# A change to a kernel

A Trainium2 kernel in raw Bass. Each change is traced through the code before it is run; then its result is given, and at the end why.

## The inputs

From the reference program:

~~~python
kernel_name = 'mk_xattn_ffn_d1_seqx_r8_d9cb2f'
~~~

The reference program's inputs, by name, type and shape:

~~~text
x: float32 [16, 128, 256]
ctx_2048: float32 [16, 128, 256]
mask_BxS2_ff1: float32 [16, 128]
L0_xattn_Wq: float32 [256, 256]
L0_xattn_bq: float32 [256]
L0_xattn_Wk: float32 [256, 256]
L0_xattn_bk: float32 [256]
L0_xattn_Wv: float32 [256, 256]
L0_xattn_bv: float32 [256]
L0_xattn_Wqf: float32 [64, 16]
L0_xattn_Wkf: float32 [64, 16]
L0_xattn_Wo: float32 [256, 256]
L0_xattn_bo: float32 [256]
L0_ffn_gate_w: float32 [256, 8]
L0_ffn_w1: float32 [8, 256, 896]
L0_ffn_w2: float32 [8, 896, 256]
L0_ffn_w3: float32 [8, 256, 896]
~~~

## The kernel

This version passes the check below. Parts that the changes do not touch are left out, as marked.

~~~python
from contextlib import ExitStack
import concourse.bass as bass
from concourse import mybir
P = 128
T, D = 2048, 256
NT = T // P
KD = D // P
NH, HD, FD = 16, 16, 64
HALF = NH * FD // KD
PAIRS = NH // 2
AUG = HD + 1
E, M = 8, 896
MB = M // P
MC = M // 2
# ... lines 15 to 20 stand in the diff
W13, W2 = KD * M, MB * D
WALL = 2 * W13 + W2
PIECE = 2 * WALL // (NT - 4)
# ... lines 24 to 28 left out
U32 = mybir.dt.uint32
ALU = mybir.AluOpType
ACT = mybir.ActivationFunctionType
AX = mybir.AxisListType
def build(nc, x, ctx, maskT, wqT, bq, wkT, bk, wvT, bv, bdq, bdk, woT, bo, gate, w1, w2, w3, out):
    bucket = nc.dram_tensor("bucket", [PAD_AT + P, ROW], F32, kind="Internal").ap()
    with ExitStack() as stack:
        def sb(name, shape, dt=F32):
            return stack.enter_context(nc.sbuf_tensor(name, shape, dt))
        def sem(name):
            return stack.enter_context(nc.semaphore(name))
        bank = [stack.enter_context(nc.psum_tensor(f"bank{i}", [P, 512], F32)) for i in range(8)]
# ... lines 41 to 44 left out
        ones = sb("ones", [P, P], BF16)
        before = sb("before", [P, P], BF16)
        expert_no = sb("expert_no", [P, E])
        expert_base = sb("expert_base", [P, E])
        token_id = sb("token_id", [P, NT], U32)
        minus_half = sb("minus_half", [P, NT])
# ... lines 51 to 56 stand in the diff
        mask_s = sb("mask_s", [P, NT])
        x_all = sb("x_all", [P, NT * D])
        c_in = sb("c_in", [P, D])
        stats = sb("stats", [P, NT, 6])
        mv = sb("mv", [P, NT, 2])
# ... lines 62 to 75 stand in the diff
        mv2 = sb("mv2", [P, 2])
        rs2 = sb("rs2", [P, 5])
        xn2 = sb("xn2", [P, D])
        rows = sb("rows", [P, 2, ROW])
        x2T = sb("x2T", [P, KD, P])
        neg_max = sb("neg_max", [P, 1])
        ex = sb("ex", [P, E])
        ex_sum = sb("ex_sum", [P, 1])
        inv_sum = sb("inv_sum", [P, 1])
        prob = sb("prob", [P, E])
        best = sb("best", [P, 8])
        best_i = sb("best_i", [P, 8], U32)
        best_f = sb("best_f", [P, 2])
        top_sum = sb("top_sum", [P, 1])
        inv_top = sb("inv_top", [P, 1])
        pick = sb("pick", [P, 2, E])
        chosen = sb("chosen", [P, E], BF16)
        counted = sb("counted", [P, E], BF16)
        slot_of = sb("slot_of", [P, E])
        picked = sb("picked", [P, 2, E])
        slot_f = sb("slot_f", [P, 2])
        slot = sb("slot", [P, 2], U32)
# ... lines 98 to 109 left out
        tab_count = sb("tab_count", [1, E], I32)
        active = sb("active", [1, ROUNDS])
        used = sb("used", [1, 2])
# ... lines 113 to 131 stand in the diff
        kv_done, kv_ready, qkv_done = sem("kv_done"), sem("kv_ready"), sem("qkv_done")
        den_step, att_ready = sem("den_step"), sem("att_ready")
        attT_done, attT_ready, proj_done = sem("attT_done"), sem("attT_ready"), sem("proj_done")
        xb_ready, x2_ready, x2_stored = sem("xb_ready"), sem("x2_ready"), sem("x2_stored")
        stats2_ready, mv2_ready, rs2_step = sem("stats2_ready"), sem("mv2_ready"), sem("rs2_step")
        xn2_ready, rows_ready = sem("xn2_ready"), sem("rows_ready")
        x2T_done, x2T_ready, logits_done = sem("x2T_done"), sem("x2T_ready"), sem("logits_done")
        max_ready, exp_ready, top_step, chosen_ready = sem("max_ready"), sem("exp_ready"), sem("top_step"), sem("chosen_ready")
        rank_done, slot_step, slot_ready, scattered = sem("rank_done"), sem("slot_step"), sem("slot_ready"), sem("scattered")
        counts_done, list_step, list_ready, pads_stored = sem("counts_done"), sem("list_step"), sem("list_ready"), sem("pads_stored")
        pad0_stored = sem("pad0_stored")
        gate_pass = sem("gate_pass")
        x_in_loaded = [sem(f"x_in_loaded{i}") for i in range(4)]
        xT_done, x_hi_ready, x_lo_ready = sem("xT_done"), sem("x_hi_ready"), sem("x_lo_ready")
        h_done, silu_ready, g_ready = sem("h_done"), sem("silu_ready"), sem("g_ready")
        gT_done, g_hi_ready, g_lo_ready = sem("gT_done"), sem("g_hi_ready"), sem("g_lo_ready")
        y_done, y_ready, y_added, meta_ready = sem("y_done"), sem("y_ready"), sem("y_added"), sem("meta_ready")
        def settle(eng):
            eng.sem_inc(gate_pass, 1)
        def steps_of_attention(eng, step, between=None):
            step(0)
            if between:
                between()
            step(1)
            step(2)
            with eng.Fori(3, NT - 3) as s:
                step(s)
            for s in range(NT - 3, NT + 3):
                step(s)
        def live(s, ahead):
            return not isinstance(s, int) or 0 <= s + ahead < NT
        def piece_of(s):
            return s - 2 if not isinstance(s, int) or 2 <= s < NT - 2 else None
# ... lines 165 to 172 left out
        def tile_live(t, ahead):
            return not isinstance(t, int) or t + ahead >= 0
        def tiles_used(eng):
            return eng.value_load(tab_used[0:1, 0:1], min_val=0, max_val=4 * ROUNDS - SURE) + SURE
        def weight_rows(e):
            return (
                (0, W13, w1[e].rearrange("(k p) m -> p k m", p=P), M),
                (W13, W13, w3[e].rearrange("(k p) m -> p k m", p=P), M),
                (2 * W13, W2, w2[e].rearrange("(k p) m -> p k m", p=P), D),
            )
# ... lines 183 to 217 stand in the diff
                    sp.dma_start(c_in[:], ctx[bass.ds((s + 1) * P, P), :]).then_inc(c_loaded, 16)
# ... lines 219 to 224 stand in the diff
                n = sp.value_load(tab_count[0:1, e:e + 1], min_val=0, max_val=T)
                done = pad0_stored if e == 0 else pads_stored
                sp.dma_start(bucket[bass.ds(n + e * CAP, P), :], pad_rows[:]).then_inc(done, 16)
            for e in range(2, E):
                sp.wait_ge(expert_ready, max(2, e - 1))
                load_expert(e)
                sp.wait_ge(raw_loaded[e % 2], 48 * (e // 2 + 1))
                sp.sem_inc(raw_ready, 1)
        @block.gpsimd
        def _(pool):
            pool.memset(pad_rows[:], 0.0).then_inc(zeroed, 1)
            pool.memset(ident[:], 0.0).then_inc(zeroed, 1)
            pool.memset(before[:], 0.0).then_inc(zeroed, 1)
# ... lines 238 to 255 left out
            def inverse_root(r, var, half, step_sem, done):
                pool.tensor_scalar(r[0], var, EPS, None, ALU.add).then_inc(step_sem, 1)
                pool.wait_ge(step_sem, done + 1)
                pool.tensor_tensor(r[1], r[0], half, ALU.pow).then_inc(step_sem, 1)
                pool.wait_ge(step_sem, done + 2)
                pool.tensor_tensor(r[2], r[1], r[1], ALU.mult).then_inc(step_sem, 1)
                pool.wait_ge(step_sem, done + 3)
                pool.tensor_tensor(r[3], r[2], r[0], ALU.mult).then_inc(step_sem, 1)
                pool.wait_ge(step_sem, done + 4)
                settle(pool)
                pool.tensor_scalar(r[2], r[3], -0.5, 1.5, ALU.mult, ALU.add).then_inc(step_sem, 1)
                pool.wait_ge(step_sem, done + 5)
                pool.tensor_tensor(r[4], r[1], r[2], ALU.mult).then_inc(step_sem, 1)
            def inverse_roots(a, b, done):
                pool.wait_ge(mv_ready, b)
                settle(pool)
                inverse_root([rs1[:, i, a:b] for i in range(5)], mv[:, a:b, 1], minus_half[:, a:b], rs1_step, done)
# ... lines 273 to 278 stand in the diff
                    pool.wait_ge(slot_ready, s - 2)
                    settle(pool)
# ... lines 281 to 302 stand in the diff
            def add(t, v):
                pool.wait_ge(y_ready, t + 1)
                if tile_live(t, -1):
                    pool.wait_ge(y_added, 16 * t)
                settle(pool)
                pool.indirect_dma_start(out=out, out_offset=bass.IndirectOffsetOnAxis(ap=meta[:, v, 0:1].bitcast(U32), axis=0),
                                        in_=y[:, v, :], in_offset=None, compute_op=ALU.add).then_inc(y_added, 16)
# ... lines 310 to 330 left out
        def _(pe):
            def transposes(s):
                pe.wait_ge(xn_ready, s + 1)
                pe.wait_ge(c_loaded, 16 * (s + 1))
                for i, src in enumerate((xn, c_in)):
                    for k in range(KD):
                        last = nc.tensor.transpose(bank[4][:, (KD * i + k) * P:(KD * i + k + 1) * P],
                                                   src[:, k * P:(k + 1) * P], ident[:])
                last.then_inc(tr_done, 1)
            def project(b, w, at, done):
                for h in range(KD):
                    for k in range(KD):
                        last = nc.tensor.matmul(bank[b][:, h * P:(h + 1) * P], w[:, k, h * P:(h + 1) * P],
                                                xcT[:, at + k, :], start=(k == 0), stop=(k == KD - 1))
                last.then_inc(done, 1)
            def query_features(h):
                for j in range(HALF // P):
# ... lines 348 to 394 stand in the diff
                        pe.wait_ge(exp_ready, s - 1)
                    for k in range(KD):
                        last = nc.tensor.transpose(bank[7][:, k * P:(k + 1) * P],
# ... lines 398 to 431 stand in the diff
            pe.wait_ge(list_ready, 6)
            def x_transposes(t, u):
                pe.wait_ge(x_in_loaded[u], 16 * (t // 4 + 1))
                for k in range(KD):
                    last = nc.tensor.transpose(bank[7][:, k * P:(k + 1) * P], x_in[:, u, k * P:(k + 1) * P], ident[:])
                last.then_inc(xT_done, 1)
            def slot_at(t):
                e = pe.value_load(tab_expert[0:1, bass.ds(t, 1)], min_val=0, max_val=E - 1)
# ... lines 440 to 467 left out
            def mix(t, u):
# ... lines 469 to 472 left out
                for k in range(MB):
                    if k in (0, MC // P):
                        pe.wait_ge(g_ready, 2 * t + (1 if k == 0 else 2))
                    b, at = (4, k) if k < 4 else (5, k - 4)
                    last = nc.tensor.transpose(bank[b][:, at * P:(at + 1) * P], g[:, k * P:(k + 1) * P], ident[:])
                    if k in (3, MB - 1):
                        last.then_inc(gT_done, 1)
            x_transposes(0, 0)
            rounds_of_mixture(pe, mix)
            output(tiles_used(pe) - 1)
        @block.scalar
# ... lines 484 to 490 stand in the diff
                    last = nc.scalar.activation(dst[:, h, :], bank[b][:, h * P:(h + 1) * P], ACT.Identity,
                                                bias=bias[:, h:h + 1])
# ... lines 493 to 532 stand in the diff
                at = act.value_load(tab_row[0:1, bass.ds(t, 1)], min_val=0, max_val=PAD_AT)
                if tile_live(t, -4):
                    act.wait_ge(meta_ready, t - 3)
                act.dma_start(x_in[:, u, :], bucket[bass.ds(at, P), :]).then_inc(x_in_loaded[u], 16)
            def evacuate_x(t):
                act.wait_ge(xT_done, t + 1)
                nc.scalar.copy(x_hi[:].rearrange("p k n -> p (k n)"), bank[7][:, 0:D]).then_inc(x_hi_ready, 1)
# ... lines 540 to 557 left out
            act.wait_ge(scattered, 32 * NT)
# ... lines 559 to 569 left out
            settle(act)
        @block.vector
# ... lines 572 to 579 stand in the diff
                    nc.vector.bn_aggr(mv[:, n, :], stats[:, n, :]).then_inc(mv_ready, 1)
            def normalise(s):
                nc.vector.tensor_scalar(xn[:], x_all[:, bass.ds(s * D, D)], mv[:, bass.ds(s, 1), 0:1].rearrange("p a b -> p (a b)"),
# ... lines 583 to 671 stand in the diff
                        dve.wait_ge(x2_stored, 16 * s)
                    nc.vector.tensor_tensor(x2[:], bank[3][:, 0:D], xb[:], ALU.add).then_inc(x2_ready, 1)
                    dve.wait_ge(x2_ready, s)
                    nc.vector.bn_stats(stats2[:], x2[:]).then_inc(stats2_ready, 1)
# ... lines 676 to 687 stand in the diff
                ins.then_inc(list_step, 1)
                dve.wait_ge(list_step, done[0])
            def wide(a):
                return a.rearrange("a (o e) -> a o e", o=1).to_broadcast([1, TILES, E])
# ... lines 692 to 694 left out
            link(nc.vector.tensor_tensor(more[:], n_row[:].rearrange("a (e o) -> a e o", o=1).to_broadcast([1, E, NT]),
# ... lines 696 to 723 left out
            def split_x(t, u):
# ... lines 725 to 729 left out
                nc.vector.tensor_copy(meta[:, u, :].bitcast(U32), x_in[:, u, D:ROW].bitcast(U32)).then_inc(meta_ready, 1)
            def mix(t, u):
                for c in range(2):
                    dve.wait_ge(silu_ready, 2 * t + (c + 1))
                    nc.vector.tensor_tensor(g[:, c * MC:(c + 1) * MC], bank[2 + c][:, 0:MC], silu[:, c, :],
                                            ALU.mult).then_inc(g_ready, 1)
                split_x(t + 1, (u + 1) % 4)
                for i, (b, n) in enumerate(((4, 4), (5, MB - 4))):
                    dve.wait_ge(g_hi_ready, 2 * t + (i + 1))
                    last = nc.vector.tensor_tensor(g_lo[:, 4 * i:4 * i + n, :].rearrange("p k n -> p (k n)"),
                                                   bank[b][:, 0:n * P],
                                                   g_hi[:, 4 * i:4 * i + n, :].rearrange("p k n -> p (k n)").bitcast(F32),
                                                   ALU.subtract)
                last.then_inc(g_lo_ready, 1)
                if tile_live(t, -1):
                    first = dve.value_load(tab_first[0:1, bass.ds(t, 1)], min_val=0, max_val=1)
                    with dve.If(first):
                        e = dve.value_load(tab_expert[0:1, bass.ds(t, 1)], min_val=1, max_val=E - 2)
                        dve.wait_ge(y_done, t)
                        dve.wait_ge(raw_ready, e + 2)
                        settle(dve)
                        at = dve.snap(((e + 1) % 2) * WALL)
                        for i in range(3):
                            high_piece(at + i * W13, W13)
            split_x(0, 0)
            rounds_of_mixture(dve, mix)
def kernel(**inputs):
# ... lines 757 to 759 left out
    def block_diagonal(w):
        wide = np.zeros((P, HALF), w.dtype)
# ... lines 762 to 781 left out
~~~

## The check

Each version is built for the chip and then run in the instruction-level simulator with its race detector on. The run must end, and the outputs must be finite and agree with the reference within bounds. A version can fail by a data race, a semaphore race, a deadlock, NaN or inf, wrong values, a read of memory that it has not written, or a refusal by the build. The simulator fills memory that was never written with NaN and refuses most reads of bytes that still belong to an earlier tile.

## Change 1, to the kernel above

~~~diff
--- before.py
+++ after.py
@@ -15,6 +15,7 @@
 ROW = D + 2
 CAP = T + P
 PAD_AT = E * CAP
+X_CUT = (0, 3, 7, 11, NT)
 SURE = 2 * T // P
 ROUNDS = SURE // 4 + E // 4
 TILES = 4 * ROUNDS + 2
@@ -51,6 +52,9 @@
         pad_rows = sb("pad_rows", [P, ROW])
         wq_s, wk_s, wv_s, wo_s = (sb(n, [P, KD, D]) for n in ("wq_s", "wk_s", "wv_s", "wo_s"))
         bdq_s, bdk_s = sb("bdq_s", [P, HALF]), sb("bdk_s", [P, HALF])
+        wide_halves = sb("wide_halves", [P, 4, KD, D], F32R)
+        wv_hi, wv_lo, wo_hi, wo_lo = (wide_halves[:, i] for i in range(4))
+        bdk_hi, bdk_lo = sb("bdk_hi", [P, HALF], F32R), sb("bdk_lo", [P, HALF], F32R)
         bq_s, bk_s = sb("bq_s", [P, KD]), sb("bk_s", [P, KD])
         bv_s, bo_s = sb("bv_s", [P, D]), sb("bo_s", [P, D])
         gate_s = sb("gate_s", [P, KD, E])
@@ -62,14 +66,16 @@
         rs1 = sb("rs1", [P, 5, NT])
         xn = sb("xn", [P, D])
         xcT = sb("xcT", [P, 2 * KD, P])
-        qT, kT = sb("qT", [P, KD, P]), sb("kT", [P, KD, P])
+        c_hi, c_lo = sb("c_hi", [P, KD, P], F32R), sb("c_lo", [P, KD, P], F32R)
+        qT = sb("qT", [P, KD, P])
+        kT_hi, kT_lo = sb("kT_hi", [P, KD, P], F32R), sb("kT_lo", [P, KD, P], F32R)
         v_aug = sb("v_aug", [P, NH, AUG])
         qf, kf = sb("qf", [P, NH * FD]), sb("kf", [P, NH * FD])
         kv = sb("kv", [P, PAIRS, 2 * AUG])
         den = sb("den", [P, NH])
         rden = sb("rden", [P, NH])
         att = sb("att", [P, NH, HD])
-        attT = sb("attT", [P, KD, P])
+        attT_hi, attT_lo = sb("attT_hi", [P, KD, P], F32R), sb("attT_lo", [P, KD, P], F32R)
         xb = sb("xb", [P, D])
         x2 = sb("x2", [P, D])
         stats2 = sb("stats2", [P, 6])
@@ -113,19 +119,23 @@
         tab_active = sb("tab_active", [1, ROUNDS], I32)
         tab_used = sb("tab_used", [1, 1], I32)
         meta = sb("meta", [P, 4, 2])
-        x_hi, x_lo = sb("x_hi", [P, KD, P], F32R), sb("x_lo", [P, KD, P], F32R)
-        g_hi, g_lo = sb("g_hi", [P, MB, P], F32R), sb("g_lo", [P, MB, P], F32R)
+        x_hi, x_lo = c_hi, c_lo
+        halves = wide_halves[:].rearrange("p i k d -> p (i k d)")
+        g_hi = halves[:, 0:M].rearrange("p (k n) -> p k n", n=P)
+        g_lo = halves[:, M:2 * M].rearrange("p (k n) -> p k n", n=P)
         y = x_all[:, 0:4 * D].rearrange("p (u d) -> p u d", u=4)
         silu = x_all[:, 4 * D:4 * D + M].rearrange("p (c m) -> p c m", c=2)
         g = x_all[:, 4 * D + M:4 * D + 2 * M]
         x_in = x_all[:, 4 * D + 2 * M:4 * D + 2 * M + 4 * ROW].rearrange("p (u d) -> p u d", u=4)
         x_loaded = [sem(f"x_loaded{i}") for i in range(4)]
-        att_w_loaded, out_w_loaded, c_loaded = sem("att_w_loaded"), sem("out_w_loaded"), sem("c_loaded")
+        kv_w_loaded, att_w_loaded, out_w_loaded, c_loaded = sem("kv_w_loaded"), sem("att_w_loaded"), sem("out_w_loaded"), sem("c_loaded")
+        att_halves, out_halves, c_hi_ready, c_lo_ready = sem("att_halves"), sem("out_halves"), sem("c_hi_ready"), sem("c_lo_ready")
+        kT_lo_ready, attT_lo_ready = sem("kT_lo_ready"), sem("attT_lo_ready")
         raw_loaded = [sem("raw_loaded0"), sem("raw_loaded1")]
         raw_ready, hi_ready, expert_ready = sem("raw_ready"), sem("hi_ready"), sem("expert_ready")
         consts_ready, zeroed = sem("consts_ready"), sem("zeroed")
         stats_ready, mv_ready, rs1_step, xn_ready = sem("stats_ready"), sem("mv_ready"), sem("rs1_step"), sem("xn_ready")
-        tr_done, xcT_ready = sem("tr_done"), sem("xcT_ready")
+        tr_done = sem("tr_done")
         k_done, q_done, v_done = sem("k_done"), sem("q_done"), sem("v_done")
         kT_ready, qT_ready, v_ready = sem("kT_ready"), sem("qT_ready"), sem("v_ready")
         kf_done, qf_done, kf_ready, qf_ready = sem("kf_done"), sem("qf_done"), sem("kf_ready"), sem("qf_ready")
@@ -183,35 +193,21 @@
         block = stack.enter_context(nc.Block())
         @block.sync
         def _(sp):
-            def load_expert(e):
-                for at, n, src, width in weight_rows(e):
+            def load_expert(e, parts=slice(0, 3)):
+                for at, n, src, width in weight_rows(e)[parts]:
                     dst = raw[:, (e % 2) * WALL + at:(e % 2) * WALL + at + n]
                     sp.dma_start(dst.rearrange("p (k m) -> p k m", m=width), src).then_inc(raw_loaded[e % 2], 16)
-            for i in range(4):
-                w = NT // 4 * D
-                src = x[i * (T // 4):(i + 1) * (T // 4), :].rearrange("(n p) d -> p n d", p=P)
-                sp.dma_start(x_all[:, i * w:(i + 1) * w].rearrange("p (n d) -> p n d", d=D), src).then_inc(x_loaded[i], 16)
+            for i, (a, b) in enumerate(zip(X_CUT, X_CUT[1:])):
+                src = x[a * P:b * P, :].rearrange("(n p) d -> p n d", p=P)
+                sp.dma_start(x_all[:, a * D:b * D].rearrange("p (n d) -> p n d", d=D), src).then_inc(x_loaded[i], 16)
                 if i == 0:
                     sp.dma_start(c_in[:], ctx[0:P, :]).then_inc(c_loaded, 16)
-                    for dst, src in ((wk_s, wkT), (wq_s, wqT), (wv_s, wvT)):
-                        sp.dma_start(dst[:], src.rearrange("(k p) n -> p k n", p=P)).then_inc(att_w_loaded, 16)
-                    for dst, src in ((bk_s, bk), (bq_s, bq)):
-                        sp.dma_start(dst[:], src).then_inc(att_w_loaded, 16)
-                    sp.dma_start(bv_s[:], bv.to_broadcast([P, D])).then_inc(att_w_loaded, 16)
-                    sp.dma_start(mask_s[:], maskT).then_inc(att_w_loaded, 16)
-                    for dst, src in ((bdk_s, bdk), (bdq_s, bdq)):
-                        sp.dma_start(dst[:], src).then_inc(att_w_loaded, 16)
             sp.dma_start(wo_s[:], woT.rearrange("(k p) n -> p k n", p=P)).then_inc(out_w_loaded, 16)
             sp.dma_start(gate_s[:], gate.rearrange("(k p) n -> p k n", p=P)).then_inc(out_w_loaded, 16)
             sp.dma_start(bo_s[:], bo.to_broadcast([P, D])).then_inc(out_w_loaded, 16)
-            load_expert(0)
-            load_expert(1)
             sp.wait_ge(consts_ready, 1)
             sp.dma_start(out[T:T + P, :], pad_rows[:, 0:D]).then_inc(x2_stored, 16)
             sp.dma_start(bucket[PAD_AT:PAD_AT + P, :], pad_rows[:]).then_inc(pads_stored, 16)
-            for e in range(2):
-                sp.wait_ge(raw_loaded[e], 48)
-                sp.sem_inc(raw_ready, 1)
             def step(s):
                 if live(s, 1):
                     sp.wait_ge(tr_done, s + 1)
@@ -219,6 +215,14 @@
                 if live(s, -1):
                     sp.wait_ge(x2_ready, s)
                     sp.dma_start(out[bass.ds((s - 1) * P, P), :], x2[:]).then_inc(x2_stored, 16)
+                if isinstance(s, int) and s < 3:
+                    load_expert(0 if s < 2 else 1, slice(0, 2) if s == 0 else slice(2, 3) if s == 1 else slice(1, 3))
+                    if s == 1:
+                        load_expert(1, slice(0, 1))
+                    if s == 2:
+                        for e in range(2):
+                            sp.wait_ge(raw_loaded[e], 48)
+                            sp.sem_inc(raw_ready, 1)
             steps_of_attention(sp, step)
             sp.wait_ge(list_ready, 1)
             for e in range(E):
@@ -273,6 +277,9 @@
             def low_piece(at, n):
                 return pool.tensor_tensor(w_lo[:, bass.ds(at, n)], raw[:, bass.ds(at, n)],
                                           w_hi[:, bass.ds(at, n)].bitcast(F32), ALU.subtract)
+            def low_context(s):
+                pool.wait_ge(c_hi_ready, s + 1)
+                pool.tensor_tensor(c_lo[:], xcT[:, KD:2 * KD, :], c_hi[:].bitcast(F32), ALU.subtract).then_inc(c_lo_ready, 1)
             def step(s):
                 if live(s, -3):
                     pool.wait_ge(rows_ready, s - 2)
@@ -281,22 +288,25 @@
                     for k in range(2):
                         pool.indirect_dma_start(out=bucket, out_offset=bass.IndirectOffsetOnAxis(ap=slot[:, k:k + 1], axis=0),
                                                 in_=rows[:, k, :], in_offset=None).then_inc(scattered, 16)
+                if live(s, 1):
+                    low_context(s + 1)
                 piece = piece_of(s)
                 if piece is not None:
                     pool.wait_ge(hi_ready, s - 1)
                     last = low_piece(piece * PIECE, PIECE)
                     if isinstance(s, int) and s == NT - 3:
                         last.then_inc(expert_ready, 2)
+                if live(s, 0):
+                    pool.tensor_tensor(xb[:], x_all[:, bass.ds(s * D, D)], bo_s[:], ALU.add).then_inc(xb_ready, 1)
                 if live(s, -1):
                     pool.wait_ge(mv2_ready, s)
                     settle(pool)
                     inverse_root([rs2[:, i:i + 1] for i in range(5)], mv2[:, 1:2], minus_half[:, 0:1], rs2_step, 6 * (s - 1))
-                if live(s, 0):
-                    pool.tensor_tensor(xb[:], x_all[:, bass.ds(s * D, D)], bo_s[:], ALU.add).then_inc(xb_ready, 1)
             pool.wait_ge(consts_ready, 2)
-            inverse_roots(0, 4, 0)
+            inverse_roots(0, X_CUT[1], 0)
+            low_context(0)
             pool.wait_ge(out_w_loaded, 48)
-            steps_of_attention(pool, step, lambda: inverse_roots(4, NT, 6))
+            steps_of_attention(pool, step, lambda: inverse_roots(X_CUT[1], NT, 6))
             pool.wait_ge(x2_stored, 16 * (NT + 1))
             pool.wait_ge(list_ready, 6)
             settle(pool)
@@ -348,47 +358,72 @@
                     last = nc.tensor.matmul(bank[h][:, j * P:(j + 1) * P], bdq_s[:, j * P:(j + 1) * P],
                                             qT[:, h, :], start=True, stop=True)
                 last.then_inc(qf_done, 1)
+            def halves_product(out_ap, lhs, rhs, start, stop):
+                (a_hi, a_lo), (b_hi, b_lo) = lhs, rhs
+                nc.tensor.matmul(out_ap, a_hi, b_hi, start=start, stop=False)
+                nc.tensor.matmul(out_ap, a_hi, b_lo, start=False, stop=False)
+                return nc.tensor.matmul(out_ap, a_lo, b_hi, start=False, stop=stop)
+            def read(s, js):
+                for j in js:
+                    last = nc.tensor.matmul(bank[3][:, j * 2 * AUG:(j + 1) * 2 * AUG], qf[:, j * P:(j + 1) * P],
+                                            kv[:, j, :], start=True, stop=True)
+                return last
+            def gather(s, js):
+                for j in js:
+                    last = nc.tensor.matmul(bank[2][:, j * 2 * AUG:(j + 1) * 2 * AUG], kf[:, j * P:(j + 1) * P],
+                                            v_aug[:, 2 * j:2 * j + 2, :], start=True, stop=True)
+                return last
             def step(s):
                 if live(s, 0):
-                    pe.wait_ge(xcT_ready, s + 1)
+                    pe.wait_ge(c_lo_ready, s + 1)
+                    for k in range(KD):
+                        last = halves_product(bank[6][:, 0:D], (c_hi[:, k, :], c_lo[:, k, :]),
+                                              (wv_hi[:, k, :], wv_lo[:, k, :]), k == 0, k == KD - 1)
+                    last.then_inc(v_done, 1)
                     if live(s, -1):
                         pe.wait_ge(qf_ready, 2 * s - 1)
                     project(0, wk_s, KD, k_done)
+                if live(s, -3):
+                    pe.wait_ge(chosen_ready, s - 2)
+                    if live(s, -4):
+                        pe.wait_ge(slot_ready, s - 3)
+                    nc.tensor.matmul(bank[4][:, 0:E], before[:], chosen[:], start=True, stop=False)
+                    nc.tensor.matmul(bank[4][:, 0:E], ones[:], counted[:], start=False, stop=True).then_inc(rank_done, 1)
+                if live(s, -1):
+                    pe.wait_ge(qf_ready, 2 * s)
+                    pe.wait_ge(kv_ready, 2 * s)
+                    if live(s, -2):
+                        pe.wait_ge(x2_ready, s - 1)
+                    read(s - 1, range(PAIRS // 2))
+                if live(s, 0):
+                    project(1, wq_s, 0, q_done)
                 if live(s, -2):
                     pe.wait_ge(xn2_ready, s - 1)
                     for k in range(KD):
                         last = nc.tensor.transpose(bank[7][:, k * P:(k + 1) * P], xn2[:, k * P:(k + 1) * P], ident[:])
                     last.then_inc(x2T_done, 1)
-                if live(s, -1):
-                    pe.wait_ge(qf_ready, 2 * s)
-                    pe.wait_ge(kv_ready, 2 * s)
-                    if live(s, -2):
-                        pe.wait_ge(x2_ready, s - 1)
-                    for j in range(PAIRS):
-                        last = nc.tensor.matmul(bank[3][:, j * 2 * AUG:(j + 1) * 2 * AUG], qf[:, j * P:(j + 1) * P],
-                                                kv[:, j, :], start=True, stop=True)
-                    last.then_inc(qkv_done, 1)
-                if live(s, 0):
-                    project(1, wq_s, 0, q_done)
-                if live(s, -2):
-                    pe.wait_ge(x2T_ready, s - 1)
-                    for k in range(KD):
-                        last = nc.tensor.matmul(bank[7][:, 0:E], x2T[:, k, :], gate_s[:, k, :],
-                                                start=(k == 0), stop=(k == KD - 1))
-                    last.then_inc(logits_done, 1)
-                if live(s, 0):
-                    for k in range(KD):
-                        last = nc.tensor.matmul(bank[2][:, 0:D], xcT[:, KD + k, :], wv_s[:, k, :],
-                                                start=(k == 0), stop=(k == KD - 1))
-                    last.then_inc(v_done, 1)
                 if live(s, 1):
                     if live(s, -3):
                         pe.wait_ge(slot_ready, s - 2)
                     transposes(s + 1)
-                if live(s, 0):
-                    pe.wait_ge(kT_ready, s + 1)
-                    for h in range(KD):
-                        nc.tensor.matmul(bank[5 + h][:], kT[:, h, :], bdk_s[:], start=True, stop=True).then_inc(kf_done, 1)
+                for h in range(KD):
+                    if live(s, 0):
+                        pe.wait_ge(kT_lo_ready, s + 1)
+                        pe.wait_ge(v_ready, s + 1)
+                        halves_product(bank[5 + h][:], (kT_hi[:, h, :], kT_lo[:, h, :]), (bdk_hi[:], bdk_lo[:]),
+                                       True, True).then_inc(kf_done, 1)
+                    if h == 0 and live(s, -2):
+                        pe.wait_ge(x2T_ready, s - 1)
+                        for k in range(KD):
+                            last = nc.tensor.matmul(bank[7][:, 0:E], x2T[:, k, :], gate_s[:, k, :],
+                                                    start=(k == 0), stop=(k == KD - 1))
+                        last.then_inc(logits_done, 1)
+                if live(s, -1):
+                    read(s - 1, range(PAIRS // 2, PAIRS)).then_inc(qkv_done, 1)
+                if live(s, 0):
+                    pe.wait_ge(qT_ready, s + 1)
+                    query_features(0)
+                    query_features(1)
                 if live(s, -1):
                     pe.wait_ge(att_ready, s)
                     if live(s, -2):
@@ -398,34 +433,27 @@
                                                    att[:].rearrange("p h d -> p (h d)")[:, k * P:(k + 1) * P], ident[:])
                     last.then_inc(attT_done, 1)
                 if live(s, 0):
-                    pe.wait_ge(qT_ready, s + 1)
-                    query_features(0)
-                if live(s, -1):
-                    pe.wait_ge(attT_ready, s)
+                    pe.wait_ge(kf_ready, 2 * s + 1)
+                    if live(s, -1):
+                        pe.wait_ge(kv_ready, 2 * s)
+                    gather(s, range(PAIRS // 2))
+                if live(s, -1):
+                    pe.wait_ge(attT_lo_ready, s)
+                    if isinstance(s, int) and s == 1:
+                        pe.wait_ge(out_halves, 2)
                     for k in range(KD):
-                        last = nc.tensor.matmul(bank[3][:, 0:D], attT[:, k, :], wo_s[:, k, :],
-                                                start=(k == 0), stop=(k == KD - 1))
+                        last = halves_product(bank[3][:, 0:D], (attT_hi[:, k, :], attT_lo[:, k, :]),
+                                              (wo_hi[:, k, :], wo_lo[:, k, :]), k == 0, k == KD - 1)
                     last.then_inc(proj_done, 1)
                 if live(s, 0):
-                    query_features(1)
                     pe.wait_ge(kf_ready, 2 * s + 2)
-                    pe.wait_ge(v_ready, s + 1)
-                    for j in range(PAIRS):
-                        last = nc.tensor.matmul(bank[2][:, j * 2 * AUG:(j + 1) * 2 * AUG], kf[:, j * P:(j + 1) * P],
-                                                v_aug[:, 2 * j:2 * j + 2, :], start=True, stop=True)
-                    last.then_inc(kv_done, 1)
-                if live(s, -2):
-                    pe.wait_ge(chosen_ready, s - 1)
-                    if live(s, -3):
-                        pe.wait_ge(slot_ready, s - 2)
-                    if live(s, 1):
-                        pe.wait_ge(xcT_ready, s + 2)
-                    nc.tensor.matmul(bank[4][:, 0:E], before[:], chosen[:], start=True, stop=False)
-                    nc.tensor.matmul(bank[4][:, 0:E], ones[:], counted[:], start=False, stop=True).then_inc(rank_done, 1)
+                    gather(s, range(PAIRS // 2, PAIRS)).then_inc(kv_done, 1)
             pe.wait_ge(consts_ready, 2)
             transposes(0)
-            pe.wait_ge(att_w_loaded, 144)
+            pe.wait_ge(kv_w_loaded, 64)
+            pe.wait_ge(att_w_loaded, 80)
             pe.wait_ge(out_w_loaded, 48)
+            pe.wait_ge(att_halves, 4)
             steps_of_attention(pe, step)
             pe.wait_ge(slot_ready, NT)
             nc.tensor.matmul(bank[4][:, 0:E], ones[:], counted[:], start=True, stop=True).then_inc(counts_done, 1)
@@ -484,7 +512,8 @@
         def _(act):
             def evacuate_transposes(s):
                 act.wait_ge(tr_done, s + 1)
-                nc.scalar.copy(xcT[:].rearrange("p k n -> p (k n)"), bank[4][:]).then_inc(xcT_ready, 1)
+                nc.scalar.copy(c_hi[:].rearrange("p k n -> p (k n)"), bank[4][:, KD * P:2 * KD * P])
+                nc.scalar.copy(xcT[:].rearrange("p k n -> p (k n)"), bank[4][:]).then_inc(c_hi_ready, 1)
             def add_bias(b, dst, bias, done, ready, s):
                 act.wait_ge(done, s + 1)
                 for h in range(KD):
@@ -493,40 +522,47 @@
                 last.then_inc(ready, 1)
             def step(s):
                 if live(s, 0):
-                    add_bias(0, kT, bk_s, k_done, kT_ready, s)
+                    add_bias(0, kT_hi, bk_s, k_done, kT_ready, s)
+                    add_bias(1, qT, bq_s, q_done, qT_ready, s)
                 if live(s, -2):
                     act.wait_ge(x2T_done, s - 1)
                     nc.scalar.copy(x2T[:].rearrange("p k n -> p (k n)"), bank[7][:, 0:D]).then_inc(x2T_ready, 1)
-                if live(s, 0):
-                    add_bias(1, qT, bq_s, q_done, qT_ready, s)
+                if live(s, 1):
+                    evacuate_transposes(s + 1)
                 if live(s, -2):
                     act.wait_ge(max_ready, s - 1)
                     nc.scalar.activation(ex[:], bank[7][:, 0:E], ACT.Exp, bias=neg_max[:],
                                          accum_out=ex_sum[:]).then_inc(exp_ready, 1)
-                if live(s, 1):
-                    evacuate_transposes(s + 1)
+                if live(s, 0):
+                    for h in range(KD):
+                        act.wait_ge(qf_done, 2 * s + (h + 1))
+                        nc.scalar.activation(qf[:, h * HALF:(h + 1) * HALF], bank[h][:], ACT.Relu).then_inc(qf_ready, 1)
                 if live(s, -1):
                     act.wait_ge(attT_done, s)
-                    nc.scalar.copy(attT[:].rearrange("p k n -> p (k n)"), bank[7][:, 0:D]).then_inc(attT_ready, 1)
-                if live(s, 0):
-                    act.wait_ge(qf_done, 2 * s + 1)
-                    nc.scalar.activation(qf[:, 0:HALF], bank[0][:], ACT.Relu).then_inc(qf_ready, 1)
+                    nc.scalar.copy(attT_hi[:].rearrange("p k n -> p (k n)"), bank[7][:, 0:D]).then_inc(attT_ready, 1)
                 if live(s, -2):
                     if live(s, -3):
                         act.wait_ge(scattered, 32 * (s - 2))
                     nc.scalar.copy(rows[:, :, 0:D],
                                    xn2[:].rearrange("p (o d) -> p o d", o=1).to_broadcast([P, 2, D])).then_inc(rows_ready, 1)
                 if live(s, 0):
-                    act.wait_ge(qf_done, 2 * s + 2)
-                    nc.scalar.activation(qf[:, HALF:2 * HALF], bank[1][:], ACT.Relu).then_inc(qf_ready, 1)
                     act.wait_ge(kv_done, s + 1)
                     for i in range(2):
                         lo = i * FD
                         src = bank[2][lo:lo + FD, 0:PAIRS * 2 * AUG].rearrange("p (j c) -> p j c", c=2 * AUG)
                         nc.scalar.copy(kv[lo:lo + FD, :, i * AUG:(i + 1) * AUG],
                                        src[:, :, i * AUG:(i + 1) * AUG]).then_inc(kv_ready, 1)
+            for dst, src in ((wv_s, wvT), (wk_s, wkT)):
+                act.dma_start(dst[:], src.rearrange("(k p) n -> p k n", p=P)).then_inc(kv_w_loaded, 16)
+            act.dma_start(bk_s[:], bk).then_inc(kv_w_loaded, 16)
+            act.dma_start(bdk_s[:], bdk).then_inc(att_w_loaded, 16)
+            act.dma_start(bv_s[:], bv.to_broadcast([P, D])).then_inc(kv_w_loaded, 16)
+            act.dma_start(wq_s[:], wqT.rearrange("(k p) n -> p k n", p=P)).then_inc(att_w_loaded, 16)
+            for dst, src in ((bq_s, bq), (mask_s, maskT), (bdq_s, bdq)):
+                act.dma_start(dst[:], src).then_inc(att_w_loaded, 16)
             evacuate_transposes(0)
-            act.wait_ge(att_w_loaded, 144)
+            act.wait_ge(kv_w_loaded, 64)
+            act.wait_ge(att_w_loaded, 80)
             act.wait_ge(consts_ready, 2)
             steps_of_attention(act, step)
             def load(t, u):
@@ -572,8 +608,8 @@
         def _(dve):
             def statistics(a, b):
                 for n in range(a, b):
-                    if n % 4 == 0:
-                        dve.wait_ge(x_loaded[n // 4], 16)
+                    if n in X_CUT:
+                        dve.wait_ge(x_loaded[X_CUT.index(n)], 16)
                     nc.vector.bn_stats(stats[:, n, :], x_all[:, n * D:(n + 1) * D]).then_inc(stats_ready, 1)
                 for n in range(a, b):
                     dve.wait_ge(stats_ready, n + 1)
@@ -583,89 +619,114 @@
                                         rs1[:, 4, bass.ds(s, 1)], ALU.subtract, ALU.mult).then_inc(xn_ready, 1)
             def high_piece(at, n):
                 nc.vector.tensor_copy(w_hi[:, bass.ds(at, n)], raw[:, bass.ds(at, n)]).then_inc(hi_ready, 1)
-            statistics(0, 4)
+            def split_weights(done, *weights):
+                for hi, lo, of in weights:
+                    nc.vector.tensor_copy(hi, of).then_inc(done, 1)
+                for i, (hi, lo, of) in enumerate(weights):
+                    dve.wait_ge(done, i + 1)
+                    nc.vector.tensor_tensor(lo, of, hi.bitcast(F32), ALU.subtract).then_inc(done, 1)
+            statistics(0, X_CUT[1])
             dve.wait_ge(rs1_step, 6)
             normalise(0)
             dve.wait_ge(tr_done, 1)
             normalise(1)
-            dve.wait_ge(att_w_loaded, 144)
+            dve.wait_ge(kv_w_loaded, 64)
+            dve.wait_ge(att_w_loaded, 80)
+            split_weights(att_halves, (wv_hi, wv_lo, wv_s[:]), (bdk_hi[:], bdk_lo[:], bdk_s[:]))
             dve.wait_ge(consts_ready, 2)
+            def slots(s):
+                n = 3 * (s - 3)
+                dve.wait_ge(rank_done, s - 2)
+                nc.vector.tensor_tensor(slot_of[:], bank[4][:, 0:E], expert_base[:], ALU.add).then_inc(slot_step, 1)
+                nc.vector.tensor_tensor(counted[:], counted[:], chosen[:], ALU.add)
+                dve.wait_ge(slot_step, n + 1)
+                nc.vector.tensor_tensor(picked[:], slot_of[:].rearrange("p (o e) -> p o e", o=1).to_broadcast([P, 2, E]),
+                                        pick[:], ALU.mult).then_inc(slot_step, 1)
+                dve.wait_ge(slot_step, n + 2)
+                nc.vector.tensor_reduce(slot_f[:], picked[:], AX.X, ALU.add).then_inc(slot_step, 1)
+                dve.wait_ge(slot_step, n + 3)
+                nc.vector.tensor_copy(slot[:], slot_f[:]).then_inc(slot_ready, 1)
+            def attend(s):
+                dve.wait_ge(qkv_done, s)
+                o = bank[3][:, 0:NH * AUG].rearrange("p (h c) -> p h c", c=AUG)
+                nc.vector.tensor_scalar(den[:].rearrange("p (h o) -> p h o", o=1), o[:, :, HD:AUG], 1e-8, None,
+                                        ALU.add).then_inc(den_step, 1)
+                dve.wait_ge(den_step, 2 * s - 1)
+                nc.vector.reciprocal(rden[:], den[:]).then_inc(den_step, 1)
+                dve.wait_ge(den_step, 2 * s)
+                nc.vector.tensor_tensor(att[:], o[:, :, 0:HD], rden[:].rearrange("p (h o) -> p h o", o=1).to_broadcast([P, NH, HD]),
+                                        ALU.mult).then_inc(att_ready, 1)
+            def best_two(s):
+                n = 8 * (s - 2)
+                dve.wait_ge(exp_ready, s - 1)
+                nc.vector.reciprocal(inv_sum[:], ex_sum[:]).then_inc(top_step, 1)
+                dve.wait_ge(top_step, n + 1)
+                nc.vector.tensor_scalar(prob[:], ex[:], inv_sum[:], None, ALU.mult).then_inc(top_step, 1)
+                dve.wait_ge(top_step, n + 2)
+                settle(dve)
+                nc.vector.max(best[:], prob[:]).then_inc(top_step, 1)
+                dve.wait_ge(top_step, n + 3)
+                settle(dve)
+                nc.vector.max_index(best_i[:], best[:], prob[:]).then_inc(top_step, 1)
+                nc.vector.tensor_tensor(top_sum[:], best[:, 0:1], best[:, 1:2], ALU.add).then_inc(top_step, 1)
+            def choices(s):
+                n = 8 * (s - 2)
+                dve.wait_ge(top_step, n + 4)
+                nc.vector.tensor_copy(best_f[:], best_i[:, 0:2]).then_inc(top_step, 1)
+                dve.wait_ge(top_step, n + 5)
+                nc.vector.reciprocal(inv_top[:], top_sum[:]).then_inc(top_step, 1)
+                dve.wait_ge(top_step, n + 6)
+                if live(s, -3):
+                    dve.wait_ge(slot_ready, s - 2)
+                    dve.wait_ge(scattered, 32 * (s - 2))
+                for k in range(2):
+                    last = nc.vector.tensor_scalar(pick[:, k, :], expert_no[:], best_f[:, k:k + 1], None, ALU.is_equal)
+                last.then_inc(top_step, 1)
+                dve.wait_ge(top_step, n + 7)
+                nc.vector.tensor_scalar(rows[:, :, D + 1:D + 2].rearrange("p k o -> p (k o)"), best[:, 0:2], inv_top[:], None, ALU.mult)
+                nc.vector.tensor_copy(rows[:, :, D:D + 1].rearrange("p k o -> p (k o)").bitcast(U32),
+                                      token_id[:, bass.ds(s - 2, 1)].to_broadcast([P, 2]))
+                dve.wait_ge(top_step, n + 8)
+                nc.vector.tensor_tensor(chosen[:], pick[:, 0, :], pick[:, 1, :], ALU.add).then_inc(chosen_ready, 1)
             def step(s):
+                if live(s, 0):
+                    dve.wait_ge(v_done, s + 1)
+                    nc.vector.tensor_tensor(v_aug[:, :, 0:HD], bank[6][:, 0:D].rearrange("p (h d) -> p h d", d=HD),
+                                            bv_s[:].rearrange("p (h d) -> p h d", d=HD), ALU.add).then_inc(v_ready, 1)
                 if live(s, -3):
-                    n = 3 * (s - 3)
-                    dve.wait_ge(rank_done, s - 2)
-                    nc.vector.tensor_tensor(slot_of[:], bank[4][:, 0:E], expert_base[:], ALU.add).then_inc(slot_step, 1)
-                    nc.vector.tensor_tensor(counted[:], counted[:], chosen[:], ALU.add)
-                    dve.wait_ge(slot_step, n + 1)
-                    nc.vector.tensor_tensor(picked[:], slot_of[:].rearrange("p (o e) -> p o e", o=1).to_broadcast([P, 2, E]),
-                                            pick[:], ALU.mult).then_inc(slot_step, 1)
-                    dve.wait_ge(slot_step, n + 2)
-                    nc.vector.tensor_reduce(slot_f[:], picked[:], AX.X, ALU.add).then_inc(slot_step, 1)
-                    dve.wait_ge(slot_step, n + 3)
-                    nc.vector.tensor_copy(slot[:], slot_f[:]).then_inc(slot_ready, 1)
-                if live(s, -1):
-                    dve.wait_ge(qkv_done, s)
-                    o = bank[3][:, 0:NH * AUG].rearrange("p (h c) -> p h c", c=AUG)
-                    nc.vector.tensor_scalar(den[:].rearrange("p (h o) -> p h o", o=1), o[:, :, HD:AUG], 1e-8, None,
-                                            ALU.add).then_inc(den_step, 1)
-                    dve.wait_ge(den_step, 2 * s - 1)
-                    nc.vector.reciprocal(rden[:], den[:]).then_inc(den_step, 1)
-                    dve.wait_ge(den_step, 2 * s)
-                    nc.vector.tensor_tensor(att[:], o[:, :, 0:HD], rden[:].rearrange("p (h o) -> p h o", o=1).to_broadcast([P, NH, HD]),
-                                            ALU.mult).then_inc(att_ready, 1)
-                if live(s, -2):
-                    dve.wait_ge(logits_done, s - 1)
-                    nc.vector.tensor_reduce(neg_max[:], bank[7][:, 0:E], AX.X, ALU.max, negate=True).then_inc(max_ready, 1)
-                if live(s, 0):
-                    dve.wait_ge(v_done, s + 1)
-                    nc.vector.tensor_tensor(v_aug[:, :, 0:HD], bank[2][:, 0:D].rearrange("p (h d) -> p h d", d=HD),
-                                            bv_s[:].rearrange("p (h d) -> p h d", d=HD), ALU.add).then_inc(v_ready, 1)
+                    slots(s)
+                if live(s, 0):
+                    dve.wait_ge(kT_ready, s + 1)
+                    for h in range(KD):
+                        last = nc.vector.scalar_tensor_tensor(out=kT_lo[:, h, :], in0=bank[0][:, h * P:(h + 1) * P],
+                                                              scalar=bk_s[:, h:h + 1], in1=kT_hi[:, h, :].bitcast(F32),
+                                                              op0=ALU.add, op1=ALU.subtract)
+                    last.then_inc(kT_lo_ready, 1)
+                piece = piece_of(s)
+                if piece is not None:
+                    dve.wait_ge(raw_ready, 1 if isinstance(s, int) and s == 2 else 2)
+                    high_piece(piece * PIECE, PIECE)
                 if live(s, 2):
                     dve.wait_ge(tr_done, s + 2)
-                    if isinstance(s, int) and s == 2:
+                    if isinstance(s, int) and s + 2 == X_CUT[1]:
                         dve.wait_ge(rs1_step, 12)
                     normalise(s + 2)
-                piece = piece_of(s)
-                if piece is not None:
-                    if isinstance(s, int) and s == 2:
-                        dve.wait_ge(raw_ready, 2)
-                    high_piece(piece * PIECE, PIECE)
-                if live(s, 0):
-                    for h in range(KD):
+                for h in range(KD):
+                    if live(s, 0):
                         dve.wait_ge(kf_done, 2 * s + (h + 1))
                         nc.vector.tensor_scalar(kf[:, h * HALF:(h + 1) * HALF], bank[5 + h][:], 0.0,
                                                 mask_s[:, bass.ds(s, 1)], ALU.max, ALU.mult).then_inc(kf_ready, 1)
+                    if h == 0 and live(s, -2):
+                        dve.wait_ge(logits_done, s - 1)
+                        nc.vector.tensor_reduce(neg_max[:], bank[7][:, 0:E], AX.X, ALU.max, negate=True).then_inc(max_ready, 1)
+                if live(s, -1):
+                    attend(s)
                 if live(s, -2):
-                    n = 8 * (s - 2)
-                    dve.wait_ge(exp_ready, s - 1)
-                    nc.vector.reciprocal(inv_sum[:], ex_sum[:]).then_inc(top_step, 1)
-                    dve.wait_ge(top_step, n + 1)
-                    nc.vector.tensor_scalar(prob[:], ex[:], inv_sum[:], None, ALU.mult).then_inc(top_step, 1)
-                    dve.wait_ge(top_step, n + 2)
-                    settle(dve)
-                    nc.vector.max(best[:], prob[:]).then_inc(top_step, 1)
-                    dve.wait_ge(top_step, n + 3)
-                    settle(dve)
-                    nc.vector.max_index(best_i[:], best[:], prob[:]).then_inc(top_step, 1)
-                    nc.vector.tensor_tensor(top_sum[:], best[:, 0:1], best[:, 1:2], ALU.add).then_inc(top_step, 1)
-                    dve.wait_ge(top_step, n + 4)
-                    nc.vector.tensor_copy(best_f[:], best_i[:, 0:2]).then_inc(top_step, 1)
-                    dve.wait_ge(top_step, n + 5)
-                    nc.vector.reciprocal(inv_top[:], top_sum[:]).then_inc(top_step, 1)
-                    dve.wait_ge(top_step, n + 6)
-                    if live(s, -3):
-                        dve.wait_ge(slot_ready, s - 2)
-                        dve.wait_ge(scattered, 32 * (s - 2))
-                    for k in range(2):
-                        last = nc.vector.tensor_scalar(pick[:, k, :], expert_no[:], best_f[:, k:k + 1], None, ALU.is_equal)
-                    last.then_inc(top_step, 1)
-                    dve.wait_ge(top_step, n + 7)
-                    nc.vector.tensor_scalar(rows[:, :, D + 1:D + 2].rearrange("p k o -> p (k o)"), best[:, 0:2], inv_top[:], None, ALU.mult)
-                    nc.vector.tensor_copy(rows[:, :, D:D + 1].rearrange("p k o -> p (k o)").bitcast(U32),
-                                          token_id[:, bass.ds(s - 2, 1)].to_broadcast([P, 2]))
-                    dve.wait_ge(top_step, n + 8)
-                    nc.vector.tensor_tensor(chosen[:], pick[:, 0, :], pick[:, 1, :], ALU.add).then_inc(chosen_ready, 1)
-                if live(s, -1):
+                    best_two(s)
+                if live(s, -1):
+                    dve.wait_ge(attT_ready, s)
+                    nc.vector.tensor_tensor(attT_lo[:].rearrange("p k n -> p (k n)"), bank[7][:, 0:D],
+                                            attT_hi[:].rearrange("p k n -> p (k n)").bitcast(F32), ALU.subtract).then_inc(attT_lo_ready, 1)
                     dve.wait_ge(proj_done, s)
                     dve.wait_ge(xb_ready, s)
                     if live(s, -2):
@@ -676,12 +737,19 @@
                     dve.wait_ge(stats2_ready, s)
                     settle(dve)
                     nc.vector.bn_aggr(mv2[:], stats2[:]).then_inc(mv2_ready, 1)
+                if live(s, -2):
+                    choices(s)
+                if live(s, -1):
                     dve.wait_ge(rs2_step, 6 * s)
                     if live(s, -2):
                         dve.wait_ge(rows_ready, s - 1)
                     nc.vector.tensor_scalar(xn2[:], x2[:], mv2[:, 0:1], rs2[:, 4:5],
                                             ALU.subtract, ALU.mult).then_inc(xn2_ready, 1)
-            steps_of_attention(dve, step, lambda: statistics(4, NT))
+            def between():
+                statistics(X_CUT[1], NT)
+                dve.wait_ge(out_w_loaded, 48)
+                split_weights(out_halves, (wo_hi, wo_lo, wo_s[:]))
+            steps_of_attention(dve, step, between)
             done = [0]
             def link(ins):
                 done[0] += 1
~~~

### Trace

1. Hunks in order.
 - Constants: `X_CUT = (0, 3, 7, 11, NT)`.
 - SBUF: adds `wide_halves`, `bdk_hi/lo`, `c_hi/lo`, `kT_hi/lo`, `attT_hi/lo`. `x_hi/x_lo` and `g_hi/g_lo` become views.
 - Semaphores: adds `kv_w_loaded`, `att_halves`, `out_halves`, `c_hi_ready`, `c_lo_ready`, `kT_lo_ready`, `attT_lo_ready`; drops `xcT_ready`.
 - SP: x is cut unevenly, attention weights move to the ACT queue, and the expert loads and `raw_ready` increments move into steps 0 to 2.
 - Pool: adds `low_context`; the `xb` add moves ahead of the `mv2_ready` wait.
 - PE: split products, v moves to bank 6, reads and gathers are cut in half, and the rank matmul moves to `live(s, -3)`.
 - ACT: copies reordered, weight DMAs added.
 - DVE: split weights, reordered helpers, `high_piece` waits on `raw_ready` 1 or 2.

2. Space. `wide_halves` is 4*2*256*4 = 8192 B per partition, `bdk` halves 4096, c halves 2048, kT and attT extra 1024 each. Removed are x halves 2048 and g halves 7168. Growth is 7168 B. Several allocations are left out, so no total can be formed. The view `halves[:, M:2*M]` ends at 1792 of 2048 elements and fits.

3. x loading. `statistics(0, 3)` waits for `x_loaded[0]`; n = 3, 7 and 11 are in `X_CUT` and wait for indices 1 to 3. `normalise(3)` comes at s = 1, where `s + 2 == X_CUT[1]` gives the wait on `rs1_step` 12. That closes the first-use question for columns 3 onwards.

4. Weight counts. `kv_w_loaded` gets wv, wk, bk, bv = 64. `att_w_loaded` gets bdk, wq, bq, mask, bdq = 80. Both match the waits. `split_weights` with two pairs increments two highs and two lows, so PE waits for 4; the output pair gives 2, awaited at s = 1.

5. Can `xcT` or `c_hi` be overwritten while read? ACT's evacuation for s+1 follows `add_bias(1, ..., q_done, ...)`, hence q_done s+1. PE's v product precedes that in order, and it waited on `c_lo_ready` s+1, so Pool's read is finished too. `c_lo` for s+1 is written after `c_hi_ready` s+2, which inherits the same waits. Closed.

6. Bank 4. `transposes(s + 1)` follows PE's wait on `c_lo_ready` s+1 and, from s = 3, on `slot_ready` s-2. The rank matmul needs `chosen_ready` s-2, reached in DVE's step s-1. Over s = 3..NT+2 the slots run NT times, matching the final `slot_ready` NT.

7. Banks 0, 5, 6 and 7. The v product in bank 6 follows the previous step's PE wait on `kf_ready` 2s, and kf overwrites it after `v_ready` s+1. DVE's read of bank 0 for `kT_lo` is closed by PE's wait on `kT_lo_ready` before `query_features(0)`. `attT_lo` reads bank 7 before DVE produces `xn2`, and the next x2T waits for `xn2_ready`. No conflict appears there.

8. Banks 2 and 3. The first-half read waits for `x2_ready` s-1 from s = 2. The projection into bank 3 waits for `attT_lo_ready` s, after DVE's `attend`. The gather into bank 2 waits for `kv_ready` 2s from s = 1. Both hold.

9. The moved `xb` add. Which wait keeps Pool from overwriting the single buffer `xb` before DVE has read it? Previously Pool in step s did `pool.wait_ge(mv2_ready, s)` first. That semaphore comes from `bn_aggr` after DVE's `tensor_tensor(x2[:], bank[3][:, 0:D], xb[:], ...)`, so the read of tile s-1 was closed. Now the add precedes that wait.

10. By hand. Step 0: Pool writes tile 0, `xb_ready` = 1. Step 1: no scatter; `low_context(2)` waits for `c_hi_ready` 3; `piece_of(1)` is None; Pool then writes tile 1 into the same `xb`, making `xb_ready` 2. `c_hi_ready` 3 comes from ACT's `evacuate_transposes(2)`, which needs q_done 2 and tr_done 3. PE issues those transposes in step 1 before the att transposes and the output projection. DVE reads `xb` for tile 0 only after `proj_done` 1, with `xb_ready >= 1`. So Pool's second write needs nothing from that read, and DVE's wait for 1 needs nothing from that write. `settle` only increments `gate_pass` and is no wait. The two accesses are unordered, and by the chain the write tends to land first, replacing tile 0's residual.

11. Can the machine get as far as DVE's read in step 1? `tr_done` 3 needs `xn_ready` 3, given by `normalise(2)` in DVE's step 0, and c_in from SP's step 1, whose load comes before its `x2_ready` 1 wait. The rest of step 1 waits on nothing of step 2. So the conflict is met there.

12. The moved `raw_ready`. SP in step 2 first does `sp.wait_ge(x2_ready, s)`, i.e. 2, then loads the rest of expert 1 and does `sp.sem_inc(raw_ready, 1)`. DVE's step 0 gives no `x2_ready`, step 1 gives 1, and step 2 gives 2 near its end. But `piece_of(2)` is 0, so DVE first does `dve.wait_ge(raw_ready, 1 ...)`. The remaining printed increments are SP's, later still. SP waits for DVE's x2 of step 2 and DVE waits for SP's increment: a cycle on every schedule. The expert parts themselves are complete, three DMAs each, 48.

13. Remaining places. `scattered` 32*(s-2) in `choices` matches Pool's scatters through step s. `pick` and `chosen` are rewritten after `slots(s)` has waited for `rank_done` s-2. ACT's `qf` write follows the second-half read in PE order. These hold.

14. Weighing. Two faults stand. The `xb` overwrite is unordered on every schedule and is met in step 1, at DVE's residual add for tile 0. The SP and DVE cycle blocks step 2, so it would appear later, as a hang. With the race detector on, the forecast is a data race on `xb` first, the deadlock behind it.

Verdict before the run: it fails with a data race (chance of passing: 2 in 100).

### Result

The version failed with a data race.

~~~text
RaceCondition: Single-core race (core 0)
READ(xb) without proper synchronization with prior op WRITE(xb) which is Pool instruction #38, but this READ is only synchronized with Pool instructions through #36.
Prior Instruction I-346 :  PL TensorTensor out=[dt.float32@xb_set:[[256, 128], [1, 256]]] in=[dt.float32@x_all_set+256:[[4096, 128], [1, 256]], dt.float32@bo_s_set:[[256, 128], [1, 256]]] op=AluOpType.add  update:S[xb_ready]++1
Current Instruction I-5746 : DVE TensorTensor wait:S[xb_ready]>=1 out=[dt.float32@x2_set:[[256, 128], [1, 256]]] in=[dt.float32@bank3_set:[[512, 128], [1, 256]], dt.float32@xb_set:[[256, 128], [1, 256]]] op=AluOpType.add  update:S[x2_ready]++1
~~~

## Trying a fix

Steps 9 and 10 found this race: Pool #38 writes xb for tile 1, while DVE's READ(xb) waits only for `xb_ready` 1, covering Pool through #36. Pool must wait for `x2_ready` s before overwriting. Step 12's cycle is mended too, by moving SP's expert block ahead of its x2 wait.

~~~diff
--- before.py
+++ after.py
@@ -213,7 +213,4 @@
                     sp.wait_ge(tr_done, s + 1)
                     sp.dma_start(c_in[:], ctx[bass.ds((s + 1) * P, P), :]).then_inc(c_loaded, 16)
-                if live(s, -1):
-                    sp.wait_ge(x2_ready, s)
-                    sp.dma_start(out[bass.ds((s - 1) * P, P), :], x2[:]).then_inc(x2_stored, 16)
                 if isinstance(s, int) and s < 3:
                     load_expert(0 if s < 2 else 1, slice(0, 2) if s == 0 else slice(2, 3) if s == 1 else slice(1, 3))
@@ -224,4 +221,7 @@
                             sp.wait_ge(raw_loaded[e], 48)
                             sp.sem_inc(raw_ready, 1)
+                if live(s, -1):
+                    sp.wait_ge(x2_ready, s)
+                    sp.dma_start(out[bass.ds((s - 1) * P, P), :], x2[:]).then_inc(x2_stored, 16)
             steps_of_attention(sp, step)
             sp.wait_ge(list_ready, 1)
@@ -298,4 +298,6 @@
                         last.then_inc(expert_ready, 2)
                 if live(s, 0):
+                    if live(s, -1):
+                        pool.wait_ge(x2_ready, s)
                     pool.tensor_tensor(xb[:], x_all[:, bass.ds(s * D, D)], bo_s[:], ALU.add).then_inc(xb_ready, 1)
                 if live(s, -1):
~~~

`x2_ready` s follows DVE's read of tile s-1, and that read needs only the `xb_ready` s of Pool's previous step, so the new wait closes no cycle. The add stays ahead of the root. SP now releases `raw_ready` after `tr_done` 3 and the loads, without `x2_ready` 2; every count stays as it was. The risk left is a later fault that the first race hid, perhaps in the omitted lines or in the numeric bounds of the split products. Chance of passing: 84 in 100.

The patched version passed the check.

The pass confirms both mends together, not each alone; the patched version was not run on a chip. It cures the race. The stores of tiles 0 and 1 give up their places ahead of the expert loads of steps 1 and 2; the add could instead go behind `mv2_ready`. "covering Pool through #36" is false: `xb_ready` 1 covers tile 0's earlier add; #36 likely comes through `rs1_step` 12. "needs only" is also false: DVE's step needs `c_lo_ready` s+1, from Pool's previous step.

## Why change 1 failed

The deciding rule comes from the code and the message: before a single buffer is rewritten, its last reader on another engine must be ordered ahead of the write, by a wait or a chain of waits. In the first kernel `mv2_ready` s gave it, through `stats2_ready` and `bn_aggr`.

A chip could be harmed too: the Trainium skill's architecture page says engines run in parallel and synchronize only through semaphores, so tile 0 could take tile 1's residual (not run).

The trace in hindsight. The forecast before the first run was right. Steps 9 and 10 decided it, and both hold.

The failing run settles which fault is met first. It does not show step 12's cycle, which was not run to; by the code that cycle is real. The patched version has the expert block ahead of SP's wait for x2, so its pass fits step 12, but no run had that cycle as its only fault. Step 2 left the space total open because of omitted allocations; both versions got past the build.

To carry over. When a write to a single buffer is moved ahead of a wait in a software-pipelined step, check whether that wait was the only proof that the previous tile's reader on another engine had finished. When semaphore increments are moved behind another wait, check that this wait does not depend on work that the released engine does only after its own wait for those increments.
